# A change to a kernel

A Trainium2 kernel in Tile for eight cores. Each change is traced through the code before it is run; then its result is given, and at the end why.

## The inputs

From the reference program:

~~~python
kernel_name = 'mk_conv_seq_d2_conv_nchw64_1021e3'
~~~

The reference program's inputs, by name, type and shape, before any split over the cores:

~~~text
x: bfloat16 [16, 64, 64, 64]
L0_conv_conv_w1: bfloat16 [64, 64, 3, 3]
L0_conv_conv_b1: bfloat16 [64]
L0_conv_conv_w2: bfloat16 [64, 64, 3, 3]
L0_conv_conv_b2: bfloat16 [64]
L0_conv_in_proj_w: bfloat16 [64, 256]
L0_conv_conv1d_w: bfloat16 [128, 1, 4]
L0_conv_conv1d_b: bfloat16 [128]
L0_conv_x_proj_w: bfloat16 [128, 36]
L0_conv_dt_proj_w: bfloat16 [4, 128]
L0_conv_dt_proj_b: bfloat16 [128]
L0_conv_A_log: bfloat16 [128, 16]
L0_conv_D: bfloat16 [128]
L0_conv_out_proj_w: bfloat16 [128, 64]
L1_conv_w_cam: bfloat16 [64, 64]
L1_conv_w_q: bfloat16 [32, 64]
L1_conv_w_k: bfloat16 [32, 64]
L1_conv_w_v: bfloat16 [64, 64]
L1_conv_w_bn: bfloat16 [64, 128]
~~~

## The kernel

This version passes the check below.

~~~python
import concourse.bass as bass
import concourse.tile as tile
from concourse import mybir
from concourse.masks import make_identity
F32 = mybir.dt.float32
I32 = mybir.dt.int32
BF = mybir.dt.bfloat16
AF = mybir.ActivationFunctionType
ALU = mybir.AluOpType
AX = mybir.AxisListType
T = 1024
CHUNKS = (((0, 1024), (1024, 1024), (2048, 1024), (3072, 1024)),
          ((0, 1024), (1024, 1024), (2048, 1024), (3072, 512), (3584, 512)))
NS = 16
PIECES = ((0, 4), (4, 7), (7, 8))
def input_shard_spec():
    return {"x": (("core_a", "core_b", "hbm"), None, None, None)}
def kernel(tc, ins, outs):
    nc = tc.nc
    out = outs[0]
    with tc.sbuf_pool(name="sb", bufs=1) as sb, tc.psum_pool(name="ps", bufs=1) as ps:
        K(tc, nc, ins, out, sb, ps).run()
class Im:
    pass
class InOrder:
    def __init__(self, tc, eng):
        self.tc, self.eng = tc, eng
    def __getattr__(self, name):
        f = getattr(self.eng, name)
        def g(*a, **k):
            return self.tc.keep_in_program_order(f(*a, **k))
        return g
class Engines:
    def __init__(self, tc, nc):
        self.dram_tensor = nc.dram_tensor
        for e in ("tensor", "vector", "scalar", "gpsimd", "sync"):
            setattr(self, e, InOrder(tc, getattr(nc, e)))
class K:
    def __init__(self, tc, nc, ins, out, sb, ps):
        self.tc, self.nc, self.ins, self.out, self.sb, self.ps = tc, Engines(tc, nc), ins, out, sb, ps
        self.raw = nc
        self.pw = {k[8:]: v for k, v in ins.items() if k.startswith("L0_conv_")}
        self.aw = {k[8:]: v for k, v in ins.items() if k.startswith("L1_conv_")}
        self.n = 0
    def t(self, shape, dt, tag, bufs=1):
        self.n += 1
        return (self.scan if tag in ("da", "dl", "db", "h", "br", "cr") else self.sb).tile(shape, dt, name=f"{tag}_{self.n}", tag=tag, bufs=bufs)
    def big(self):
        self.n += 1
        return self.ps.tile([128, 1024], F32, name=f"big_{self.n}", tag="big", bufs=2)
    def yb(self):
        self.n += 1
        return self.ps.tile([128, 1024], F32, name=f"y_{self.n}", tag="y", bufs=1)
    def mm(self, shape=(128, 512), dt=F32):
        self.n += 1
        tag = "av" if self.swap else "m"
        return self.ps.tile(list(shape), dt, name=f"m_{self.n}", tag=tag, bufs=1)
    def av(self):
        self.n += 1
        if self.late and self.mp is not None:
            self.job_evac()
        self.swap = self.late and not self.swap
        for f in self.pend.pop(self.swap, []):
            f()
        tag = "m" if self.swap else "av"
        return self.ps.tile([128, 512], F32, name=f"av_{self.n}", tag=tag, bufs=1)
    def job(self, pe, evac, eng="v", first=True):
        self.mq[0 if first else 1].append((pe, evac, eng))
    def job_evac(self, eng="va"):
        if self.mp is not None and self.mp[2] in eng:
            ev, x, _ = self.mp
            self.mp = None
            ev(x)
            return True
        return False
    def job_start(self):
        if self.mp is None:
            for q in self.mq:
                if q:
                    pe, ev, e = q.pop(0)
                    self.mp = (ev, pe(), e)
                    return
    def later(self, d, f):
        assert d > 0
        self.misc.setdefault(self.hs + d, []).append(f)
    def run_misc(self):
        for f in self.misc.pop(self.hs, []):
            f()
        self.job_evac()
    def run(self):
        self.misc, self.hs = {}, 0
        scan_pool = self.tc.sbuf_pool(name="scan", bufs=1)
        self.scan = scan_pool.__enter__()
        self.hold, self.inflight, self.block = False, 0, False
        self.tail, self.sends, self.swap, self.late = False, [], False, False
        self.pend = {}
        self.mq, self.mp = ([], []), None
        self.groups, self.units, self.cur_av, self.acc_ev = [], [], None, None
        self.t_dve = self.t_act = 0.0
        z = self.t([128, 512], BF, "P", 3)
        nc0 = self.nc
        nc0.vector.memset(z[:], 0.0)
        pz = self.yb()
        def warm(n):
            for _ in range(n):
                nc0.tensor.matmul(pz[:, 0:512], z[:, 0:128], z[:], start=True, stop=True)
        warm(7)
        self.weights()
        self.conv_alloc()
        self.conv_weights(1, lambda: warm(2))
        self.conv1(0, 8, True)
        self.conv1(8, 17, True)
        self.conv_weights(2, lambda: None)
        self.scan_weights()
        warm(4)
        self.conv2(0, 8, True)
        self.conv2(8, 16, True)
        warm(3)
        im = self.im = [self.setup_image(0), self.setup_image(1)]
        self.pre([(im[0], 0)], [], True)
        steps = [(i, c, k) for i in range(2) for c in range(len(CHUNKS[i])) for k in range(NS // 2)]
        N = len(steps)
        def at(st, f):
            self.misc.setdefault(int(2 * st), []).append(f)
        at(-3, lambda: self.conv1(17, 33))
        at(0.5, lambda: self.conv2(16, 32))
        at(1, self.attn_weights)
        at(2, lambda: self.pre([(im[0], 1)], [(im[0], 0), (im[0], 1)]))
        at(3, lambda: self.conv1(33, 49))
        at(5, lambda: self.conv2(32, 48))
        at(7, lambda: self.pre([(im[0], 2), (im[1], 2)], [(im[0], 2), (im[1], 2)]))
        at(9, lambda: self.conv1(49, 64))
        at(12, lambda: self.conv2(48, 64))
        at(15, lambda: self.pre([(im[0], 3), (im[1], 3)], [(im[0], 3), (im[1], 3)]))
        at(23, lambda: self.pre([(im[1], 0), (im[1], 1)], [(im[1], 0), (im[1], 1)]))
        self.S = {}
        for s in range(-3, N + 2):
            if s + 3 < N:
                i, c, k = steps[s + 3]
                self.loads(s + 3, im[i], c, k)
            if 0 <= s + 2 < N:
                self.da(s + 2)
            for m in range(2):
                self.hs = 2 * s + m
                if 0 <= s < N:
                    self.scan1(s, m)
                if m == 0:
                    self.dbu_ahead(s, N)
                self.run_misc()
                if 0 <= s < N:
                    f = self.S[s].n / T
                    self.fill((3.0 if s < 46 else 3.8) * f, 1.04 * f)
                self.job_start()
                while self.sends:
                    self.sends.pop(0)()
            if 0 <= s < N:
                self.hc(s)
            if 2 <= s <= N + 1:
                self.sums(s - 2)
                i, c, k = steps[s - 2]
                if k == NS // 2 - 1:
                    self.later(2, lambda i=i, c=c: self.post(im[i], c))
        scan_pool.__exit__(None, None, None)
        recv_pool = self.tc.sbuf_pool(name="recv", bufs=1)
        self.recv = recv_pool.__enter__()
        self.tail, self.late, self.nb = True, True, 0
        while self.misc or self.work() or self.mp or any(self.mq):
            self.hs += 1
            self.run_misc()
            if self.work():
                self.unit()
            self.job_start()
            while self.sends:
                self.sends.pop(0)()
        recv_pool.__exit__(None, None, None)
    def fill(self, dve, act):
        self.t_dve += dve
        self.t_act += act
        while self.work() and not self.block and self.t_act + 0.9 <= self.t_dve:
            self.unit()
            self.t_act += 0.9
            if not self.job_evac("a"):
                self.job_start()
        if not self.work():
            self.t_act = max(self.t_act, self.t_dve)
    def weights(self):
        nc, t, pw, aw = self.nc, self.t, self.pw, self.aw
        self.xin = t([128, 64, 64], BF, "vT", 2)
        xf = self.ins["x"].rearrange("b c h w -> (b c) h w")
        self.wb, self.cw, self.cb, self.cbs = [], [], [], []
        for k in (1, 2):
            wb = t([128, 128, 9], BF, "h", 4)
            nc.vector.memset(wb[0:64, 64:128, :], 0.0)
            nc.vector.memset(wb[64:128, 0:64, :], 0.0)
            b0 = t([128, 1], BF, f"cb{k}b")
            self.wb.append((wb, b0))
        def conv_dma(k):
            wb, b0 = self.wb[k - 1]
            for im in range(2):
                (nc.scalar, nc.sync)[im].dma_start(
                    out=wb[64 * im:64 * im + 64, 64 * im:64 * im + 64, :].rearrange("p a b -> p (a b)"),
                    in_=pw[f"conv_w{k}"].rearrange("o i a b -> o (i a b)"))
            for im in range(2):
                nc.scalar.dma_start(out=b0[64 * im:64 * im + 64, :], in_=pw[f"conv_b{k}"][:].unsqueeze(1))
        conv_dma(1)
        nc.sync.dma_start(out=self.xin[:, 0:18, :], in_=xf[:, 0:18, :])
        conv_dma(2)
        D = self.D = {}
        def load(name, shape):
            if name not in D:
                D[name] = t(shape, BF, *{"c1": ("fw", 2), "wj": ("res", 2)}.get(name, (name,)))
            return nc.sync.dma_start
        for im in range(2):
            load("win", [128, 256])(out=D["win"][64 * im:64 * im + 64, :], in_=pw["in_proj_w"][:, :])
        load("xp", [128, 36])(out=D["xp"][:], in_=pw["x_proj_w"][:, :])
        load("dtw", [4, 128])(out=D["dtw"][:], in_=pw["dt_proj_w"][:, :])
        load("c1", [128, 128, 4])(out=D["c1"][:].rearrange("p d j -> p (d j)"),
             in_=pw["conv1d_w"].rearrange("d a j -> (d a j)").unsqueeze(0).broadcast_to([128, 512]))
        for name in ("conv1d_b", "dt_proj_b", "D"):
            load(name, [128, 1])(out=D[name][:], in_=pw[name][:].unsqueeze(1))
        alv = pw["A_log"].rearrange("(g d) n -> n d g", d=8)
        for n in range(NS):
            load("al", [128, NS])(out=D["al"][8 * n:8 * n + 8, :], in_=alv[n])
        for r0, r1 in ((18, 34), (34, 64)):
            nc.sync.dma_start(out=self.xin[:, r0:r1, :], in_=xf[:, r0:r1, :])
        load("wq", [32, 64])(out=D["wq"][:], in_=aw["w_q"][:, :])
        load("wk", [32, 64])(out=D["wk"][:], in_=aw["w_k"][:, :])
        load("wcam", [64, 64])(out=D["wcam"][:], in_=aw["w_cam"][:, :])
        load("wbn", [64, 128])(out=D["wbn"][:], in_=aw["w_bn"][:, :])
        load("wv", [128, 64])(out=D["wv"][64:128, :], in_=aw["w_v"][:, :])
        for im in range(2):
            load("wo", [128, 2, 64])(out=D["wo"][:, im, :], in_=pw["out_proj_w"][:, :])
        self.wo = D["wo"]
        idf = t([128, 128], F32, "idf")
        make_identity(self.raw, idf[:])
        idb = t([128, 128], BF, "idb")
        nc.vector.tensor_copy(idb[:], idf[:])
        self.idf, self.idb = idf, idb
    def conv_weights(self, k, between):
        nc, t = self.nc, self.t
        wb, b0 = self.wb[k - 1]
        wt = t([128, 9, 128], BF, f"cwt{k}")
        for n0, n1, tag in ((0, 5, "m"), (5, 9, "av")):
            p = self.ps.tile([128, 5, 128], BF, name=f"cwp{k}{n0}", tag=tag, bufs=1)
            for j in range(n0, n1):
                self.nc.tensor.transpose(p[:, j - n0, :], wb[:, :, j], self.idb[:])
            nc.vector.tensor_copy(wt[:, n0:n1, :], p[:, 0:n1 - n0, :])
        self.cw.append(wt)
        between()
        b1 = t([128, 1], F32, f"cb{k}f")
        nc.vector.tensor_copy(b1[:], b0[:])
        b2 = t([128, 1], F32, f"cb{k}s")
        nc.vector.tensor_scalar(b2[:], b1[:], 0.01, None, ALU.mult)
        self.cbs.append(b2)
        self.cb.append(b1)
    def scan_weights(self):
        nc, t, D = self.nc, self.t, self.D
        idf, idb = self.idf, self.idb
        self.win, self.xp = D["win"], D["xp"]
        p = self.mm((4, 128), BF)
        nc.tensor.transpose(p[:], self.xp[:, 0:4], idb[:])
        xpT = t([4, 128], BF, "xpT")
        nc.vector.tensor_copy(xpT[:], p[:])
        p = self.mm((128, 128))
        nc.tensor.matmul(p[:], xpT[:], D["dtw"][:], start=True, stop=True)
        self.wdt = t([128, 128], BF, "wdt")
        nc.vector.tensor_copy(self.wdt[:], p[:])
        wj = t([128, 4, 128], BF, "res", 2)
        for j in range(4):
            nc.vector.tensor_tensor(wj[:, j, :], self.win[:, 0:128], D["c1"][:, :, j], ALU.mult)
        self.wj = wj
        def vec(key):
            b1 = t([128, 1], F32, key + "f")
            nc.vector.tensor_copy(b1[:], D[key][:])
            return b1
        self.c1b = vec("conv1d_b")
        self.dtb = vec("dt_proj_b")
        Dv = vec("D")
        self.diagD = t([128, 128], BF, "diagD")
        nc.vector.tensor_scalar(self.diagD[:], idf[:], Dv[:], None, ALU.mult)
        i8 = t([128, 8], F32, "i8")
        nc.vector.tensor_reduce(i8[:], idf[:].rearrange("p (n d) -> p d n", d=8), axis=AX.X, op=ALU.add)
        self.sel = t([128, 4, 32], BF, "sel")
        nc.vector.memset(self.sel[:], 0.0)
        for r in range(4):
            nc.vector.tensor_copy(self.sel[:, r, 8 * r:8 * r + 8], i8[:])
        alf = t([128, NS], F32, "alf")
        nc.vector.tensor_scalar(alf[:], D["al"][:], 85.0, None, ALU.min)
        ae = t([128, NS], F32, "ae")
        nc.scalar.activation(ae[:], alf[:], AF.Exp)
        self.A = t([128, NS], F32, "A")
        nc.vector.tensor_scalar(self.A[:], ae[:], -1.0, None, ALU.mult)
    def attn_weights(self):
        nc, t, D = self.nc, self.t, self.D
        idf, idb = self.idf, self.idb
        self.gT = t([64, 2, 64], BF, "gT")
        self.gb = t([64, 128], F32, "gb")
        self.wvc = t([64, 128], BF, "wvc")
        self.wbnT = t([128, 64], BF, "wbnT")
        ga = t([64, 64], F32, "gabs")
        g1 = t([64, 1], F32, "g1")
        def mm(shape, dt, f):
            def pe():
                p = self.mm(shape, dt)
                f(p)
                return p
            return pe
        def evac_g(p):
            nc.vector.tensor_copy(self.gT[:, 0, :], p[:])
            nc.vector.tensor_copy(self.gT[:, 1, :], p[:])
            nc.scalar.activation(ga[:], p[:], AF.Abs, accum_out=g1[:])
        def evac_b(p):
            g2 = t([64, 1], F32, "g2")
            nc.vector.tensor_reduce(g2[:], p[:], axis=AX.X, op=ALU.add)
            g3 = t([64, 1], F32, "g3")
            nc.vector.tensor_scalar(g3[:], g1[:], g2[:], 0.5, ALU.add, ALU.mult)
            nc.vector.tensor_copy(self.gb[:], g3[:].to_broadcast([64, 128]))
        self.job(mm((64, 64), F32, lambda p: nc.tensor.matmul(p[:], D["wq"][:], D["wk"][:], start=True, stop=True)), evac_g)
        self.job(mm((64, 64), BF, lambda p: nc.tensor.transpose(p[:], D["wcam"][:], idb[0:64, 0:64])),
                 lambda p: nc.vector.tensor_copy(self.wvc[:, 64:128], p[:]))
        self.job(mm((64, 64), F32, lambda p: nc.tensor.transpose(p[:], ga[:], idf[0:64, 0:64])), evac_b)
        self.job(mm((128, 64), BF, lambda p: nc.tensor.transpose(p[:], D["wbn"][:], idb[0:64, 0:64])),
                 lambda p: nc.vector.tensor_copy(self.wbnT[:], p[:]))
        self.job(mm((64, 64), F32, lambda p: nc.tensor.matmul(p[:], D["wv"][64:128, :], self.wbnT[64:128, :], start=True,
                                                              stop=True)),
                 lambda p: nc.vector.tensor_copy(self.wvc[:, 0:64], p[:]))
    def conv_alloc(self):
        self.y1 = self.t([128, 64, 64], BF, "vT", 2)
        self.y2 = self.t([128, 64, 64], BF, "xk", 2)
    def conv1(self, r0, r1, first=False):
        self.conv(self.xin, self.y1, 0, r0, r1, first)
    def conv2(self, r0, r1, first=False):
        self.conv(self.y1, self.y2, 1, r0, r1, first)
    def conv(self, src, dst, k, row0, row1, first):
        nc, t = self.nc, self.t
        taps = [(1, 1)] + [(a, b) for a in range(3) for b in range(3) if (a, b) != (1, 1)]
        self.flush()
        self.block = True
        p = self.big()
        for r0 in range(row0, row1, 8):
            r1 = min(r0 + 8, row1)
            off = 64 * (r0 - row0)
            po = p[:, off:off + 64 * (r1 - r0)].rearrange("p (r w) -> p r w", w=64)
            for q, (dy, dx) in enumerate(taps):
                lo = max(r0, 1 - dy)
                hi = min(r1, 65 - dy)
                wl, wh = max(0, 1 - dx), min(64, 65 - dx)
                self.nc.tensor.matmul(
                    po[:, lo - r0:hi - r0, wl:wh], self.cw[k][:, dy * 3 + dx, :],
                    src[:, lo + dy - 1:hi + dy - 1, wl + dx - 1:wh + dx - 1],
                    start=(q == 0), stop=(q == 8))
        if first:
            self.conv_evac(dst, k, row0, row1, p, first)
        else:
            self.later(1 if self.hs >= -4 else 2, lambda: self.conv_evac(dst, k, row0, row1, p, first))
    def conv_evac(self, dst, k, row0, row1, p, first):
        nc = self.nc
        self.block = False
        x = p[:, 0:64 * (row1 - row0)]
        y = dst[:, row0:row1, :].rearrange("p r w -> p (r w)")
        if first:
            lo = self.t([128, T], F32, "qp", 2)
            n = 64 * (row1 - row0)
            nc.scalar.activation(lo[:, 0:n], x, AF.Identity, bias=self.cbs[k][:], scale=0.01)
            nc.vector.scalar_tensor_tensor(y, x, self.cb[k][:], lo[:, 0:n], ALU.add, ALU.max)
        else:
            nc.scalar.activation(y, x, AF.Identity, bias=self.cb[k][:])
            def leak():
                z = self.t([128, T], BF, "P", 3)[:, 0:64 * (row1 - row0)]
                nc.vector.tensor_scalar(z, y, 0.01, None, ALU.mult)
                nc.vector.tensor_tensor(y, y, z, ALU.max)
            self.later(max(1 if self.hs < 4 else 2, -self.hs), leak)
            self.t_act += 1.0
    def setup_image(self, i):
        t = self.t
        im = Im()
        im.i = i
        im.u, im.zs, im.dr, im.acc = {}, {}, {}, {}
        im.xk = None
        im.carry = t([128, NS], BF, "carry", 2)
        im.xm = im.res = im.mc = None
        im.done, im.stored, im.piece = [], [], {}
        im.final = i == 0
        im.mine = self.nc.dram_tensor(f"mine_{i}", [64, 4096], BF)
        return im
    def pre(self, us_of, zs_of, first=False):
        nc, t = self.nc, self.t
        H = (slice(0, 512), slice(512, 1024))
        us = {}
        self.flush()
        def store(im, name, c, src, rows, eng=nc.scalar):
            delay = 1 if name == "du" else 2
            d = nc.dram_tensor(f"{name}_{im.i}_{c}", [rows, T], BF)
            im.dr.setdefault(c, {})[name] = d
            if first and name == "u":
                self.misc.setdefault(-4, []).append(lambda: nc.sync.dma_start(out=d[:, :], in_=src))
            elif first:
                eng.dma_start(out=d[:, :], in_=src)
            else:
                self.later(delay, lambda: nc.sync.dma_start(out=d[:, :], in_=src))
        def project(group, w, taps):
            ps = [self.big() for _ in group]
            for q in range(2):
                for n, j in enumerate(taps):
                    for (im, c), p in zip(group, ps):
                        pt = slice(64 * im.i, 64 * im.i + 64)
                        y = self.y2[pt].rearrange("p r w -> p (r w)")
                        s0 = c * T + 512 * q
                        sh = 3 - j
                        lo = max(s0, sh)
                        nc.tensor.matmul(p[:, 512 * q + lo - s0:512 * q + 512], w(pt, j), y[:, lo - sh:s0 + 512 - sh],
                                         start=(n == 0), stop=(n == len(taps) - 1))
            return ps
        pu = project(us_of, lambda pt, j: self.wj[pt, j, :], (3, 2, 1, 0))
        def rest():
            for (im, c), p in zip(us_of, pu):
                us[im.i, c] = t([128, T], BF, "u", 2)
                nc.scalar.activation(us[im.i, c][:], p[:], AF.Silu, bias=self.c1b[:])
            for (im, c), p in zip(zs_of, project(zs_of, lambda pt, j: self.win[pt, 128:256], (3,))):
                z = t([128, T], BF, "zs", 2)
                nc.scalar.activation(z[:], p[:], AF.Silu)
                store(im, "zs", c, z[:], 128)
            for im, c in us_of:
                u = us[im.i, c]
                de = t([128, T], BF, "de", 2)
                p = self.big()
                for q in range(2):
                    nc.tensor.matmul(p[:, H[q]], self.wdt[:], u[:, H[q]], start=True, stop=True)
                nc.scalar.activation(de[:], p[:], AF.Softplus, bias=self.dtb[:])
                store(im, "de", c, de[:], 128)
                du = t([128, T], BF, "du", 2)
                def mul(eng, im=im, c=c, du=du, de=de, u=u):
                    eng.tensor_tensor(du[:], de[:], u[:], ALU.mult)
                    store(im, "du", c, du[:], 128, nc.sync)
                if first:
                    mul(nc.vector)
                else:
                    self.later(2, lambda mul=mul: mul(nc.gpsimd))
            bcs = t([64, T], BF, "bcs", 2)
            p = self.big()
            for q in range(2):
                for n, (im, c) in enumerate(us_of):
                    nc.tensor.matmul(p[32 * n:32 * n + 32, H[q]], self.xp[:, 4:36], us[im.i, c][:, H[q]], start=True,
                                     stop=True, tile_position=(0, 32 * n))
            m = 32 * len(us_of)
            nc.scalar.activation(bcs[0:m, :], p[0:m, :], AF.Copy)
            for n, (im, c) in enumerate(us_of):
                store(im, "bc", c, bcs[32 * n:32 * n + 32, :], 32)
                store(im, "u", c, us[im.i, c][:], 128)
            self.t_act += 2 * len(us_of) + len(zs_of) + 0.9 + 3.9
            self.block = False
        if first:
            rest()
        else:
            self.block = True
            self.later(1, rest)
    def loads(self, s, im, c, k):
        nc, t = self.nc, self.t
        o = Im()
        self.S[s] = o
        t0, n = CHUNKS[im.i][c]
        o.im, o.c, o.k, o.n = im, c, k, n
        dr = im.dr[t0 // T]
        ts = slice(t0 % T, t0 % T + n)
        de, du, bc = dr["de"], dr["du"], dr["bc"]
        if k == 2:
            im.u[c] = t([128, T], BF, "ul", 2)
            nc.sync.dma_start(out=im.u[c][:, 0:n], in_=dr["u"][:, ts])
        if k == 7:
            im.zs[c] = t([128, T], BF, "zl", 2)
            nc.sync.dma_start(out=im.zs[c][:, 0:n], in_=dr["zs"][:, ts])
        dev = de[:, ts].rearrange("(j r d) t -> r d j t", r=4, d=8)
        duv = du[:, ts].rearrange("(j r d) t -> r d j t", r=4, d=8)
        r, jj = k // 2, k % 2
        o.dl = t([128, 2, T], BF, "dl", 3)
        o.db = t([128, 2, T], BF, "db", 4)
        for m in range(2):
            for tile_, view in ((o.dl, dev), (o.db, duv)):
                nc.sync.dma_start(out=tile_[:, m, 0:n],
                                  in_=view[r][:, 2 * jj + m, :].unsqueeze(0).broadcast_to([16, 8, n]))
                if k == 0 and m == 0 and tile_ is o.dl:
                    im.br = t([128, T], BF, "br", 2)
                    nc.sync.dma_start(out=im.br[:, 0:n], in_=bc[0:16, ts].unsqueeze(1).broadcast_to([16, 8, n]))
        if k == 0:
            im.cr = t([128, T], BF, "cr", 2)
            nc.sync.dma_start(out=im.cr[:, 0:n], in_=bc[16:32, ts].unsqueeze(1).broadcast_to([16, 8, n]))
        o.br, o.cr = im.br, im.cr
    def dbu_ahead(self, s, N):
        if s == 0:
            self.dbu(0, slice(1, 2))
            self.misc.setdefault(1, []).append(lambda: self.dbu(1))
            return
        if s == -1:
            self.dbu(0, slice(0, 1))
            return
        for d in (1, 2):
            if 0 <= s + d < N and (d == 2) == ((s + d) % 4 == 3):
                self.dbu(s + d)
    def dbu(self, s, h=slice(0, 2)):
        o = self.S[s]
        n = o.n
        eng = self.nc.gpsimd if s % 4 == 3 else self.nc.vector
        eng.tensor_tensor(o.db[:, h, 0:n], o.db[:, h, 0:n],
                          o.br[:, 0:n].unsqueeze(1).to_broadcast([128, h.stop - h.start, n]), ALU.mult)
    def da(self, s):
        o = self.S[s]
        o.da = []
        for m in range(2):
            g = 4 * (2 * (o.k % 2) + m) + o.k // 2
            d = self.t([128, T], F32, "da", 6)
            self.nc.scalar.activation(d[:, 0:o.n], o.dl[:, m, 0:o.n], AF.Exp, scale=self.A[:, g:g + 1])
            o.da.append(d)
    def scan1(self, s, m):
        nc = self.nc
        o = self.S[s]
        if m == 0:
            o.h = self.t([128, 2, T], BF, "h", 4)
        g = 2 * o.k + m
        init = 0.0 if o.c == 0 else o.im.carry[:, g:g + 1]
        nc.vector.tensor_tensor_scan(o.h[:, m, 0:o.n], o.da[m][:, 0:o.n], o.db[:, m, 0:o.n], init, ALU.mult, ALU.add)
    def hc(self, s):
        nc = self.nc
        o = self.S[s]
        n = o.n
        if o.c < len(CHUNKS[o.im.i]) - 1:
            nc.gpsimd.tensor_copy(o.im.carry[:, 2 * o.k:2 * o.k + 2].unsqueeze(2), o.h[:, :, n - 1:n])
        nc.gpsimd.tensor_tensor(o.h[:, :, 0:n], o.h[:, :, 0:n], o.cr[:, 0:n].unsqueeze(1).to_broadcast([128, 2, n]),
                                ALU.mult)
    def sums(self, s):
        nc = self.nc
        o = self.S.pop(s)
        im, c = o.im, o.c
        r, jj = o.k // 2, o.k % 2
        if o.k == 0:
            im.py = self.yb()
            for q in range(o.n // 512):
                nc.tensor.matmul(im.py[:, 512 * q:512 * q + 512], self.diagD[:], im.u[c][:, 512 * q:512 * q + 512],
                                 start=True, stop=False)
        for q in range(o.n // 512):
            for m in range(2):
                j = 2 * jj + m
                nc.tensor.matmul(im.py[32 * j:32 * j + 32, 512 * q:512 * q + 512], self.sel[:, r, :],
                                 o.h[:, m, 512 * q:512 * q + 512], start=False, stop=(r == 3),
                                 tile_position=(0, 32 * j))
    def post(self, im, c):
        nc, t = self.nc, self.t
        t0, n = CHUNKS[im.i][c]
        nq = n // 512
        sl = slice(t0, t0 + n)
        H = (slice(0, 512), slice(512, 1024))
        eng = "a" if im.i == 0 else "v"
        yg = t([128, T], BF, "yg", 1)
        nc.vector.tensor_tensor(yg[:, 0:n], im.py[:, 0:n], im.zs[c][:, 0:n], ALU.mult)
        x1 = t([128, T], BF, "x1", 1)
        if im.xk is None:
            im.xk = t([128, 4096], BF, "xk", 2)
            im.qp = t([128, 4096], BF, "qp", 2)
            im.vT = t([128, 32, 192], BF, "vT", 2)
            nc.gpsimd.memset(im.vT[:, :, 64:128], 1.0)
        def out_proj(q):
            def pe():
                p = self.mm()
                self.nc.tensor.matmul(p[:], self.wo[:].rearrange("p a b -> p (a b)"), yg[:, H[q]], start=True, stop=True)
                return p
            def evac(p):
                self.evac(im, x1[:, H[q]], p[:])
                if q == nq - 1:
                    self.later(2 if im.i == 0 else 1, bound)
            self.job(pe, evac, eng)
        def bound():
            xm = t([64, 1], F32, "xm", 4)
            nc.vector.tensor_reduce(xm[:], x1[0:64, 0:n], axis=AX.X, op=ALU.max, apply_absolute_value=True)
            if im.xm is not None:
                xn = t([64, 1], F32, "xm", 4)
                nc.vector.tensor_tensor(xn[:], xm[:], im.xm[:], ALU.max)
                xm = xn
            im.xm = xm
            if c == 0:
                im.x1d = nc.dram_tensor(f"x1_{im.i}", [64, 4096], BF)
            nc.sync.dma_start(out=im.x1d[:, sl], in_=x1[0:64, 0:n])
            x2 = t([64, 1], F32, "x2", 2)
            nc.vector.tensor_tensor(x2[:], xm[:], xm[:], ALU.mult)
            def pe():
                p = self.mm((128, 1))
                self.nc.tensor.matmul(p[:], self.gb[:], x2[:], start=True, stop=True)
                return p
            def evac(p):
                s = t([128, 1], F32, "s", 2)
                nc.vector.tensor_scalar(s[:], p[:], 30.0, None, ALU.is_le)
                im.s = s
                nc.vector.tensor_scalar(im.xk[:, sl], x1[:, 0:n], s[:], None, ALU.mult)
                for q in range(nq):
                    qproj(q)
                for h in range(nq):
                    values(h)
                if t0 + n == 4096:
                    self.fallback(im)
            self.later(1, lambda: self.job(pe, evac))
        def qproj(q):
            def pe():
                p = self.mm()
                self.nc.tensor.matmul(p[:], self.gT[:].rearrange("p a b -> p (a b)"), x1[0:64, H[q]], start=True, stop=True)
                return p
            def evac(p):
                dst = im.qp[:, t0 + 512 * q:t0 + 512 * q + 512]
                if im.i == 0:
                    self.nc.scalar.activation(dst, p[:], AF.Copy, scale=im.s[:])
                    self.t_act += 0.5
                else:
                    nc.vector.tensor_scalar(dst, p[:], im.s[:], None, ALU.mult)
            self.job(pe, evac, eng)
        def values(h):
            m0 = t0 // 128 + 4 * h
            def pe():
                p = self.mm()
                for q in range(4):
                    m = m0 + q
                    self.nc.tensor.matmul(p[:, 128 * q:128 * q + 128], im.xk[0:64, 128 * m:128 * m + 128], self.wvc[:],
                             start=True, stop=True)
                return p
            def evac(p):
                dst = im.vT[:, m0:m0 + 4, :].rearrange("p a (b e) -> p a b e", b=3)[:, :, 0:3:2, :]
                self.evac(im, dst, p[:].rearrange("p (a b e) -> p a b e", a=4, b=2))
                if h == nq - 1:
                    self.extend(im, c)
            self.job(pe, evac, eng)
        for q in range(nq):
            out_proj(q)
    def evac(self, im, dst, src):
        if im.i == 0:
            self.nc.scalar.activation(dst, src, AF.Copy)
            self.t_act += 0.5
        else:
            self.nc.vector.tensor_copy(dst, src)
    def extend(self, im, c):
        t0, n = CHUNKS[im.i][c]
        k1 = (t0 + n) // 128
        pending = {g[1]: g for g in self.groups if g[0] is im}
        for qb in range(k1 // 4):
            if qb in pending:
                pending[qb][3] = k1
            else:
                self.groups.append([im, qb, 0 if qb >= t0 // 512 else t0 // 128, k1])
        if k1 == 32:
            self.groups.sort(key=lambda g: (g[0].i, g[1]) if g[0] is im else (g[0].i, 0))
    def work(self):
        return self.units or self.groups
    def peek(self, j):
        while len(self.units) <= j and self.groups:
            im, qb, m0, m1 = self.groups.pop(0)
            self.units += [[im, qb, m, m == m0, m == m1 - 2, None, (m - m0) // 2] for m in range(m0, m1, 2)]
        return self.units[j] if j < len(self.units) else None
    def energy(self, u):
        if u is None or u[5] is not None:
            return
        im, qb, m = u[0:3]
        if self.tail:
            self.nb += 1
        u[5] = p = self.yb() if self.tail and self.nb % 3 == 0 else self.big()
        self.inflight += 1
        for g in range(2):
            self.nc.tensor.matmul(p[:, 512 * g:512 * g + 512],
                                  im.xk[64 * g:64 * g + 64, 128 * (m + g):128 * (m + g) + 128],
                                  im.qp[64 * g:64 * g + 64, 512 * qb:512 * qb + 512], start=True, stop=True)
    def unit(self):
        nc, t = self.nc, self.t
        u = self.peek(0)
        im, qb, m, first, end, _, _ = u
        self.energy(u)
        if not self.hold:
            self.energy(self.peek(1))
        pt = t([128, 1024], BF, "P", 3)
        nc.scalar.activation(pt[:], u[5][:], AF.Exp)
        self.inflight -= 1
        if not self.hold:
            if not self.tail:
                if not end:
                    self.energy(self.peek(2))
            elif u[6] % 2 == 0:
                self.energy(self.peek(2))
                self.energy(self.peek(3))
        if self.acc_ev is not None:
            self.acc_ev()
            self.acc_ev = None
        if first:
            self.cur_av = self.av()
        po = self.cur_av
        for g in range(2):
            nc.tensor.matmul(po[:], im.vT[:, m + g, 0:128], pt[:, 512 * g:512 * g + 512],
                             start=(first and g == 0), stop=(end and g == 1))
        if end and not self.hold and not self.tail:
            self.energy(self.peek(2))
        self.units.pop(0)
        if end:
            def ev():
                a = t([128, 512], F32, "acc", 9)
                old = im.acc.get(qb)
                r = a[:].bitcast(BF)[:, 0:512] if m == 30 else a[:]
                def close():
                    im.acc[qb] = a
                    if m == 30:
                        im.done.append(qb)
                        if im.mc is not None:
                            self.finals(im)
                if late:
                    if old is None:
                        nc.vector.tensor_copy(r, po[:])
                    else:
                        nc.vector.tensor_tensor(r, po[:], old[:], ALU.add)
                    close()
                else:
                    nc.scalar.activation(r if old is None else a[:], po[:], AF.Copy)
                    self.t_act += 0.48
                    def add():
                        if old is not None:
                            nc.gpsimd.tensor_tensor(r, a[:], old[:], ALU.add)
                        close()
                    self.later(1, add)
            late = self.late
            if self.tail or not self.work():
                ev()
            elif late:
                pend = self.pend.setdefault(self.swap, [])
                pend.append(ev)
                def run():
                    while pend:
                        pend.pop()()
                self.later(1, run)
            else:
                self.acc_ev = ev
    def channel(self, im):
        nc, t = self.nc, self.t
        e0 = t([64, 64], F32, "ce0", 2)
        e = t([64, 64], F32, "ce", 2)
        sm = t([64, 1], F32, "csm", 2)
        nm = t([64, 1], F32, "cnm", 2)
        def energy():
            p = self.mm((64, 64))
            for m in range(32):
                self.nc.tensor.matmul(p[:], im.vT[:, m, 128:192], im.vT[:, m, 128:192], start=(m == 0), stop=(m == 31))
            return p
        def rowmax(p):
            mx = t([64, 1], F32, "cmx", 2)
            nc.vector.tensor_copy(e0[:], p[:])
            nc.vector.tensor_reduce(mx[:], e0[:], axis=AX.X, op=ALU.max)
            nc.vector.tensor_scalar(nm[:], mx[:], -1.0, None, ALU.mult)
            self.later(2, lambda: self.nc.scalar.activation(e[:], e0[:], AF.Exp, bias=nm[:], accum_out=sm[:]))
            self.later(3, normalise)
        def normalise():
            r = t([64, 1], F32, "crc", 2)
            nc.vector.reciprocal(r[:], sm[:])
            at = t([64, 64], BF, "cat", 2)
            nc.vector.tensor_scalar(at[:], e[:], r[:], None, ALU.mult)
            def pe():
                p = self.mm((64, 64))
                self.nc.tensor.matmul(p[:], at[:], self.wbnT[0:64, :], start=True, stop=True)
                return p
            def evac(p):
                im.mc = t([64, 64], BF, "mc", 2)
                nc.vector.tensor_copy(im.mc[:], p[:])
                self.finals(im)
            self.later(1, lambda: self.job(pe, evac))
        self.job(energy, rowmax)
    def finals(self, im):
        if not im.final:
            return
        done, im.done = im.done, []
        for n, qb in enumerate(done):
            self.later(n + 1, lambda qb=qb: self.final(im, qb))
    def final(self, im, qb):
        nc, t = self.nc, self.t
        a = im.acc[qb][:].bitcast(BF)
        w = [None]
        def pe0():
            p = self.mm((128, 4, 128), BF)
            for j in range(4):
                nc.tensor.transpose(p[:, j, :], a[:, 128 * j:128 * j + 128], self.idb[:])
            return p
        def evac0(p):
            r = t([128, 4], F32, "fr", 2)
            nc.vector.reciprocal(r[:], p[:, :, 64])
            w[0] = t([128, 4, 64], BF, "fw", 2)
            nc.vector.tensor_tensor(w[0][:], p[:, :, 0:64], r[:].unsqueeze(2).to_broadcast([128, 4, 64]), ALU.mult)
            self.later(1, lambda: self.job(pe1, evac1))
        def pe1():
            pf = self.mm((64, 512))
            qs = slice(512 * qb, 512 * qb + 512)
            nc.tensor.matmul(pf[:], im.mc[:], im.xk[0:64, qs], start=True, stop=False)
            for j in range(4):
                nc.tensor.matmul(pf[:, 128 * j:128 * j + 128], w[0][:, j, :], self.idb[:], start=False, stop=(j == 3))
            return pf
        def evac1(pf):
            qs = slice(512 * qb, 512 * qb + 512)
            if im.i == 0:
                res = t([64, 512], BF, "res", 2)[:]
                nc.vector.scalar_tensor_tensor(res, pf[:], im.s[0:64, :], im.xk[0:64, qs], ALU.mult, ALU.add)
                nc.sync.dma_start(out=im.mine[:, qs], in_=res)
                return
            b0, b1 = [p for p in PIECES if p[0] <= qb < p[1]][0]
            h = 256 * (b1 - b0)
            mine = im.piece.setdefault(b0, self.recv_tile([128, h], f"mine_{b0}") if b0 not in im.piece else None)
            lo = 512 * (qb - b0)
            hi = lo + 512
            for half in range(2):
                x0, x1 = max(lo, h * half), min(hi, h * half + h)
                if x0 < x1:
                    nc.vector.scalar_tensor_tensor(
                        mine[64 * half:64 * half + 64, x0 - h * half:x1 - h * half], pf[:, x0 - lo:x1 - lo], im.s[0:64, :],
                        im.xk[0:64, 512 * b0 + x0:512 * b0 + x1], ALU.mult, ALU.add)
            im.stored.append(qb)
            if all(q in im.stored for q in range(b0, b1)):
                self.sends.append(lambda: self.send(im, b0, b1, mine))
        self.job(pe0, evac0, first=False)
    def recv_tile(self, shape, name):
        return self.recv.tile(shape, BF, name=name, tag=name, bufs=1)
    def send(self, im, b0, b1, mine):
        nc = self.raw
        from concourse.kernels.custom_comms.mesh import tile_mesh_allgather_device
        o = self.out.rearrange("(r i) c h w -> r i c (h w)", i=2)[:, im.i, :, 512 * b0:512 * b1]
        h = 256 * (b1 - b0)
        ev = self.recv_tile([128, 8, h], f"every_{im.i}_{b0}")
        tile_mesh_allgather_device(self.tc, ev[:], mine[:], "R p f -> S p R f", replica_groups=[list(range(8))])
        for n in range(2):
            (nc.sync, nc.gpsimd)[n].dma_start(out=o[:, :, h * n:h * n + h].rearrange("r c f -> c r f"),
                                              in_=ev[64 * n:64 * n + 64, :, :])
    def send_first(self):
        im = self.im[0]
        mine = self.recv_tile([128, 2048], "mine_first")
        for n in range(2):
            self.raw.sync.dma_start(out=mine[64 * n:64 * n + 64, :], in_=im.mine[:, 2048 * n:2048 * n + 2048])
        self.send(im, 0, 8, mine)
    def flush(self):
        self.hold = True
        while self.inflight:
            self.unit()
            self.t_act += 0.9
        self.hold = False
    def fallback(self, im):
        tc, nc, t = self.tc, self.raw, self.t
        self.later(1, lambda: self.channel(im))
        if im.i == 0:
            return
        s = t([1, 3], F32, "sall")
        si = t([1, 3], I32, "si")
        for i in range(2):
            self.nc.vector.tensor_copy(s[:, i:i + 1], self.im[i].s[0:1, :])
        self.nc.vector.tensor_tensor(s[:, 2:3], s[:, 0:1], s[:, 1:2], ALU.mult)
        self.nc.vector.tensor_copy(si[:], s[:])
        v = []
        def load():
            v.extend(nc.values_load(si[:, i:i + 1], min_val=0, max_val=1) for i in (2, 0, 1))
        def branch():
            if self.mp is not None:
                self.job_evac()
            if self.tail:
                for j in range(3):
                    self.energy(self.peek(j))
            with tc.If(v[0] < 1):
                for i in range(2):
                    with tc.If(v[1 + i] < 1):
                        self.true_max(self.im[i])
                        if i == 0:
                            nc.sync.dma_start(out=self.im[0].mine[:, :], in_=self.im[0].xk[0:64, :])
            self.sends.append(self.send_first)
            im.final = True
            if im.mc is not None:
                self.finals(im)
        self.later(2, load)
        self.later(4, branch)
    def true_max(self, im):
        tc, nc, t = self.tc, self.raw, self.t
        X = im.xk[0:64, :]
        nc.sync.dma_start(out=X, in_=im.x1d[:, :])
        vS = [t([128, 16, 64], BF, "de", 2) for _ in range(2)]
        cS = [t([128, 16, 64], BF, "bcs", 2) for _ in range(2)]
        for m in range(32):
            if m % 4 == 0:
                p = self.mm()
            nc.tensor.matmul(p[:, 128 * (m % 4):128 * (m % 4) + 128], X[:, 128 * m:128 * m + 128],
                             self.wvc[:], start=True, stop=True)
            if m % 4 == 3:
                pv = p[:].rearrange("p (a e) -> p a e", a=4)
                ms = slice(m % 16 - 3, m % 16 + 1)
                nc.vector.tensor_copy(vS[m // 16][:, ms, :], pv[:, :, 0:64])
                nc.vector.tensor_copy(cS[m // 16][:, ms, :], pv[:, :, 64:128])
        p = self.mm((64, 64))
        for m in range(32):
            nc.tensor.matmul(p[:], cS[m // 16][:, m % 16, :], cS[m // 16][:, m % 16, :], start=(m == 0), stop=(m == 31))
        mx = t([64, 1], F32, "tcmx", 2)
        nc.vector.tensor_reduce(mx[:], p[:], axis=AX.X, op=ALU.max)
        nm = t([64, 1], F32, "tcnm", 2)
        nc.vector.tensor_scalar(nm[:], mx[:], -1.0, None, ALU.mult)
        e = t([64, 64], F32, "tce", 2)
        sm = t([64, 1], F32, "tcsm", 2)
        nc.scalar.activation(e[:], p[:], AF.Exp, bias=nm[:], accum_out=sm[:])
        r = t([64, 1], F32, "tcrc", 2)
        nc.vector.reciprocal(r[:], sm[:])
        at = t([64, 64], BF, "tcat", 2)
        nc.vector.tensor_scalar(at[:], e[:], r[:], None, ALU.mult)
        p = self.mm((64, 64))
        nc.tensor.matmul(p[:], at[:], self.wbnT[0:64, :], start=True, stop=True)
        mc = t([64, 64], BF, "smc")
        nc.vector.tensor_copy(mc[:], p[:])
        qs = t([64, 128], BF, "sq")
        mx8 = t([128, 8], F32, "smx")
        nmx = t([128, 1], F32, "snm")
        sums = t([128, 8], F32, "ssum")
        rs = t([128, 1], F32, "srs")
        acc = t([128, 64], F32, "sacc")
        w = t([128, 64], BF, "sw")
        P = t([128, 512], BF, "u", 2)
        PT = t([128, 4, 128], BF, "zs", 2)
        with tc.For_i(0, 4096, 128) as i:
            xq = im.xk[0:64, bass.ds(i, 128)]
            p = self.mm((64, 128))
            nc.tensor.matmul(p[:], self.gT[:, 0, :], xq, start=True, stop=True)
            nc.vector.tensor_copy(qs[:], p[:])
            def energy(b):
                p = self.mm()
                nc.tensor.matmul(p[:], qs[:], X[:, 512 * b:512 * b + 512], start=True, stop=True)
                return p
            for b in range(8):
                p = energy(b)
                nc.vector.tensor_reduce(mx8[:, b:b + 1], p[:], axis=AX.X, op=ALU.max)
            nc.vector.tensor_reduce(nmx[:], mx8[:], axis=AX.X, op=ALU.max)
            nc.vector.tensor_scalar(nmx[:], nmx[:], -1.0, None, ALU.mult)
            for b in range(8):
                p = energy(b)
                nc.scalar.activation(P[:], p[:], AF.Exp, bias=nmx[:], accum_out=sums[:, b:b + 1])
                p = self.mm((128, 4, 128), BF)
                for j in range(4):
                    nc.tensor.transpose(p[:, j, :], P[:, 128 * j:128 * j + 128], self.idb[:])
                nc.vector.tensor_copy(PT[:], p[:])
                p = self.mm((128, 64))
                for j in range(4):
                    nc.tensor.matmul(p[:], PT[:, j, :], vS[b // 4][:, 4 * (b % 4) + j, :], start=(j == 0), stop=(j == 3))
                if b == 0:
                    nc.vector.tensor_copy(acc[:], p[:])
                else:
                    nc.vector.tensor_tensor(acc[:], p[:], acc[:], ALU.add)
            nc.vector.tensor_reduce(rs[:], sums[:], axis=AX.X, op=ALU.add)
            nc.vector.reciprocal(rs[:], rs[:])
            nc.vector.tensor_scalar(w[:], acc[:], rs[:], None, ALU.mult)
            p = self.mm((64, 128))
            nc.tensor.matmul(p[:], w[:], self.idb[:], start=True, stop=False)
            nc.tensor.matmul(p[:], mc[:], xq, start=False, stop=False)
            nc.tensor.matmul(p[:], self.idb[0:64, 0:64], xq, start=False, stop=True)
            nc.vector.tensor_copy(im.xk[64:128, bass.ds(i, 128)], p[:])
        nc.sync.dma_start(out=X, in_=im.xk[64:128, :])
~~~

## The check

Each version is built for the chip and then run in the instruction-level simulator with its race detector on. The run must end, and the outputs must be finite and agree with the reference within bounds. A version can fail by a data race, a semaphore race, a deadlock, NaN or inf, wrong values, a read of memory that it has not written, or a refusal by the build. The simulator fills memory that was never written with NaN and refuses most reads of bytes that still belong to an earlier tile. Tile gives a tile its slot at its first write; tiles of one tag take their slots in the order in which the code first writes them, while other ready work may be reordered; a deadlock over slots is found when the kernel is built. The race detector takes semaphore waits and drains, with what follows from them, as order. Queue order serves between TensorE's matmuls and transposes, except in the row-tile case below; on another engine it does not order a compute instruction's write after an earlier compute instruction's read, whatever the distance. It also counts as data races, when nothing orders them, two engines on one PSUM bank and 32-partition quadrant, reads included; two matmuls from different row tiles of one tiling mode into one bank and quadrant; and two Pool instructions in which different Q7 cores both read or both write the same 16 partitions, the cores being counted from each operand's start partition. A wait on an engine's compute instruction covers its earlier compute instructions. Most reads of SBUF or PSUM bytes last written under another tensor's name are refused, padding included.

## Change 1, to the kernel above

~~~diff
--- before.py
+++ after.py
@@ -67,8 +67,8 @@
     def job(self, pe, evac, eng="v", first=True):
         self.mq[0 if first else 1].append((pe, evac, eng))
     def job_evac(self, eng="va"):
-        if self.mp is not None and self.mp[2] in eng:
-            ev, x, _ = self.mp
+        if self.mp is not None and self.mp[2] in eng and (self.hs > 16 or self.hs >= self.mp[3] + 2):
+            ev, x = self.mp[0:2]
             self.mp = None
             ev(x)
             return True
@@ -78,7 +78,7 @@
             for q in self.mq:
                 if q:
                     pe, ev, e = q.pop(0)
-                    self.mp = (ev, pe(), e)
+                    self.mp = (ev, pe(), e, self.hs)
                     return
     def later(self, d, f):
         assert d > 0
@@ -125,10 +125,10 @@
         at(-3, lambda: self.conv1(17, 33))
         at(0.5, lambda: self.conv2(16, 32))
         at(1, self.attn_weights)
-        at(2, lambda: self.pre([(im[0], 1)], [(im[0], 0), (im[0], 1)]))
-        at(3, lambda: self.conv1(33, 49))
-        at(5, lambda: self.conv2(32, 48))
-        at(7, lambda: self.pre([(im[0], 2), (im[1], 2)], [(im[0], 2), (im[1], 2)]))
+        at(3, lambda: self.pre([(im[0], 1)], [(im[0], 0), (im[0], 1)]))
+        at(4, lambda: self.conv1(33, 49))
+        at(6, lambda: self.conv2(32, 48))
+        at(8, lambda: self.pre([(im[0], 2), (im[1], 2)], [(im[0], 2), (im[1], 2)]))
         at(9, lambda: self.conv1(49, 64))
         at(12, lambda: self.conv2(48, 64))
         at(15, lambda: self.pre([(im[0], 3), (im[1], 3)], [(im[0], 3), (im[1], 3)]))
@@ -369,7 +369,7 @@
                 z = self.t([128, T], BF, "P", 3)[:, 0:64 * (row1 - row0)]
                 nc.vector.tensor_scalar(z, y, 0.01, None, ALU.mult)
                 nc.vector.tensor_tensor(y, y, z, ALU.max)
-            self.later(max(1 if self.hs < 4 else 2, -self.hs), leak)
+            self.later(max(3 if self.hs < 4 else 2, -self.hs) if self.hs >= 0 else -self.hs, leak)
             self.t_act += 1.0
     def setup_image(self, i):
         t = self.t
@@ -435,7 +435,7 @@
                 if first:
                     mul(nc.vector)
                 else:
-                    self.later(2, lambda mul=mul: mul(nc.gpsimd))
+                    self.later(2 if self.hs < 10 else 3, lambda mul=mul: mul(nc.gpsimd))
             bcs = t([64, T], BF, "bcs", 2)
             p = self.big()
             for q in range(2):
@@ -476,8 +476,13 @@
         o.db = t([128, 2, T], BF, "db", 4)
         for m in range(2):
             for tile_, view in ((o.dl, dev), (o.db, duv)):
-                nc.sync.dma_start(out=tile_[:, m, 0:n],
-                                  in_=view[r][:, 2 * jj + m, :].unsqueeze(0).broadcast_to([16, 8, n]))
+                def ld(tile_=tile_, view=view, m=m):
+                    nc.sync.dma_start(out=tile_[:, m, 0:n],
+                                      in_=view[r][:, 2 * jj + m, :].unsqueeze(0).broadcast_to([16, 8, n]))
+                if s == NS // 2 and tile_ is o.db:
+                    self.later(2, ld)
+                else:
+                    ld()
                 if k == 0 and m == 0 and tile_ is o.dl:
                     im.br = t([128, T], BF, "br", 2)
                     nc.sync.dma_start(out=im.br[:, 0:n], in_=bc[0:16, ts].unsqueeze(1).broadcast_to([16, 8, n]))
~~~

### Trace

1. The diff, hunk by hunk.
 - `job_evac` gains a gate on `self.hs` and reads `self.mp[3]`. It affects when the PSUM tiles tagged `m` are evacuated.
 - `job_start` stores a fourth element, `self.hs`.
 - Three `pre` calls and two conv calls move: `pre` of image 0 chunk 1 (with zs of chunks 0 and 1) from step 2 to 3, conv1(33,49) from 3 to 4, conv2(32,48) from 5 to 6, and `pre` of chunk 2 from 7 to 8. These touch tags `big`, `u`, `zs`, `de`, `du`, `bcs` and the DRAM tensors made by `store`.
 - The delay of `leak` changes (tag `P`, and y1/y2 in place).
 - The delay of the `du` multiply becomes 3 half-steps when `hs >= 10`.
 - In `loads`, the two `db` DMAs of step 8 are deferred by 2 half-steps.

2. The job gate. Does any other reader unpack three elements of `self.mp`? `job_evac` now uses `self.mp[0:2]`, and the remaining uses only test `None`. `attn_weights` runs at hs 2 and queues five "v" jobs. The first starts at hs 2 and evacuates at 4, and the rest follow at 6, 8, 10 and 12. Each start is after the previous evacuation, because `job_start` requires `self.mp is None`. `evac_b` reads `g1`, which the first job wrote. Their products are used only by `post`, whose first call comes after `sums(7)` in s=9. The calls in `av` and `branch` happen in the late phase, where `self.hs > 16` holds. No lost evacuation results.

3. The leak timing.
 - conv1(17,33) is issued at hs -6, and its evacuation is at -4. There `self.hs >= 0` is false, so the delay is 4 and the leak runs at hs 0. conv2(16,32) at hs 1 reads y1 after that.
 - conv2(16,32) evacuates at hs 2, and the leak delay is max(3,-2)=3, giving hs 5. `pre` at hs 6 reads y2 rows 16 to 31 afterwards.
 - conv1(33,49) is at hs 8, evacuation 9, leak 11. conv2(32,48) at hs 12 follows it.
 - That conv2 evacuates at 13 and leaks at 15. `pre` at hs 16 follows.
 - conv1(49,64) at 18 leaks at 21, before conv2(48,64) at 24.
 Each convolution still meets leaked input.

4. Slots of `big` (two). `pre` at hs 6 takes one for `pu`, and `rest` at hs 7 evacuates it before further projections. The next conv takes one at hs 8 and evacuates it at 9. No attention unit is pending this early, since `groups` is empty before the first `extend`. No crossed wait over these slots appears.

5. The deferred `db` load. `loads(8)` is called at the start of s=5, when `self.hs` is still 9 from s=4, m=1. `later(2, ld)` lands at hs 11, the second half of s=5.
 - `rest` ran at hs 7, so the `du` multiply runs at hs 9 and creates `dr["du"]` before `loads(8)`.
 - The store of du has delay 1, so it issues at hs 10. The `ld` at 11 comes after it.
 - `dbu(8)` comes from `dbu_ahead(7)`, at hs 14, after the load.
 - The `db` tiles keep their order: `loads(9)` runs at the start of s=6, after hs 11.
 - The closure binds `tile_`, `view` and `m` by default arguments; `r`, `jj` and `n` belong to that one call.
 The deferral covers du of chunk 1. The de and bc stores of chunk 1 have delay 2 from hs 7, so they run at hs 9, within s=4, before `loads(8)`.

6. The second moved `pre`: hs 16, `rest` 17, multiply at 20, store of du at 21. Step 16 (chunk 2) is loaded at the start of s=13, with hs 25. Image 1's chunk 2 comes later. This closes.

7. What else does the first moved `pre` produce? Its `zs_of` list is `[(im[0], 0), (im[0], 1)]`. The initial call `self.pre([(im[0], 0)], [], True)` has an empty zs list, so zs of chunk 0 has only this writer. Who reads it, and when? `loads` has `if k == 7:` followed by a DMA from `dr["zs"][:, ts]`. Step 7 is image 0, c=0, k=7, and `loads(7)` is called when s+3=7, so at the start of s=4, with hs still 7.

8. Half-steps of the writer. `at(3, ...)` gives key int(6)=6, so `pre` runs in s=3, m=0. It ends with `self.later(1, rest)`, key 7, run in s=3, m=1. In `rest`, `store(im, "zs", c, z[:], 128)` creates the DRAM tensor and enters it in `im.dr` at once. The DMA itself goes through `self.later(delay, ...)` with `delay = 1 if name == "du" else 2`, so key 9, that is s=4, m=1.
 The lookup in `loads(7)` therefore finds a tensor, and no missing key stops the build. Yet the read from it is emitted before the write. In the version before, `pre` ran at hs 4, `rest` at 5 and the store at 7, so the store preceded `loads(7)` by position; the move consumes that margin.

9. Does anything else fill those bytes or order the store ahead? The name `zs_0_0` is created once, and only the deferred lambda writes it. Dependencies follow the order of the code, so the later store can only be made to wait for the earlier read. The sync DMA into `zl` thus reads 128 x 1024 bf16 elements that nobody has written. The deferral in the last hunk applies only to `o.db` at step 8 and leaves the `zl` load in place. `post` then multiplies `im.py` by this tile, so NaN would spread to `yg` if the read were let through.

10. Ranking. The gates, leaks, slots and the deferred db load all hold. The load of `zs_0_0` at hs 7 precedes its only store at hs 9 in the code, on every schedule. The forecast is a read of DRAM that was never written, met at the `zl` load, ahead of the NaN it would carry onwards.

Verdict before the run: it reads memory that it has not written, or goes out of bounds (chance of passing: 3 in 100).

### Result

The version produced NaN or inf.

~~~text
concourse.bass_interp.WorkerFailure: Worker process crashed during simulation: 1 (exit code 1), 2 (exit code 1), 3 (exit code 1), 4 (exit code 1), 5 (exit code 1), 6 (exit code 1), 7 (exit code 1), 8 (exit code 1)
Worker 1 raised bass_rust.NonfiniteError: zs_0_0 has 131072 nan elements, 100%
(The other workers' errors are in this exception's `raised`, and on stderr.)
~~~

## Trying a fix

Steps 7 to 9 found it: `loads(7)` emits the read of `zs_0_0` with `self.hs` at 7, its store comes at 9. The 131072 nan elements, 100%, are the whole 128 x 1024 tensor. The read must follow the store and precede `post` at half-step 21.

~~~diff
--- before.py
+++ after.py
@@ -469,5 +469,10 @@
         if k == 7:
             im.zs[c] = t([128, T], BF, "zl", 2)
-            nc.sync.dma_start(out=im.zs[c][:, 0:n], in_=dr["zs"][:, ts])
+            def lz():
+                nc.sync.dma_start(out=im.zs[c][:, 0:n], in_=dr["zs"][:, ts])
+            if s == NS // 2 - 1:
+                self.later(5, lz)
+            else:
+                lz()
         dev = de[:, ts].rearrange("(j r d) t -> r d j t", r=4, d=8)
         duv = du[:, ts].rearrange("(j r d) t -> r d j t", r=4, d=8)
~~~

The `zl` read moves to half-step 12, after the store at 9 and before `post` at 21. The next `zl` tile is first written at step 15's load, half-step 23, so two slots suffice and no space is added. The stores of `de`, `bc` and `du` at 9, 9 and 10 still precede their loads. What remains is a second fault in the moved convolutions or jobs that this one hid; the recount found none. Chance of passing: 82 in 100.

The patched version passed the check.

The run confirms that the `zl` load at half-step 12 meets the check; the patched version was not run on a chip. The patch cures the fault: the store at 9 now precedes the read in the code, so the read waits for it. It gives up five half-steps of the early load, for step 7 alone, and undoes no line of the change. The later `k == 7` loads already follow their stores, so no other place needs mending. The gates, leaks and `db` deferral passed with it, but no run tested each alone.

## Why change 1 failed

The deciding rule is that dependencies follow the order in which the code writes the instructions, so outside a run-time loop such as `For_i` a store emitted after a load does not feed it; that unwritten memory holds NaN comes from the check's text. Before the change, nothing but position protected these lines: `pre`, `rest` and the store came at half-steps 4, 5 and 7, the last within s=3, just ahead of `loads(7)`.

On a chip the harm is real by the code: the load would fetch whatever the DRAM held, and `post` would multiply image 0's first chunk by it. That run is not run.

The trace in hindsight. The forecast was right in cause, but the outcome was named as a read of unwritten memory, and the run reports it as NaN or inf. Steps 7 to 9 decided it, and they hold. Step 9 left open whether the read is let through; the message reports the NaN on the DRAM tensor itself, not on `yg`. The gates, leaks and `db` deferral in steps 2 to 6 recount correctly, and the patched version passed with all of them in place. Step 1 miscounts: the diff moves two `pre` calls, from 2 to 3 and from 7 to 8, and not three. Step 2 is too narrow where it says that the products are used only by `post`: `channel` and `true_max` read some of them too, but both are reached through `post`. Two of the queued jobs also read earlier products, the third `ga` and the fifth `self.wbnT`, and each starts only after the evacuation that writes what it reads, so the step's conclusion stands.

To carry over. When a producer call is moved later in a half-step schedule with deferred stores, compare each store's final half-step with the half-step at which every load of that DRAM tensor is emitted, including tensors such as zs that the first call does not write.
